# A change to a kernel

A Trainium2 kernel in raw Bass. Each change is traced through the code before it is run; then its result is given, and at the end why.

## The inputs

From the reference program:

~~~python
kernel_name = 'mk_vit_tower_d1_tok_img1024_r4_5d6909'
~~~

The reference program's inputs, by name, type and shape:

~~~text
x: float32 [16, 3, 96, 96]
L0_tok_W: float32 [768, 256]
L0_tok_b: float32 [256]
L0_tok_class_token: float32 [1, 1, 256]
L0_tok_pos_emb: float32 [1, 37, 256]
L0_attn_w_qkv: float32 [256, 768]
L0_attn_w_o: float32 [256, 256]
L0_ffn_w_queries: float32 [256, 256]
L0_ffn_keys: float32 [4, 128, 2, 32]
L0_ffn_down_embed: float32 [4096, 256]
L0_ffn_up_embed: float32 [4096, 256]
L0_ffn_w_gate: float32 [512, 256]
L0_ffn_w_up: float32 [512, 256]
L0_ffn_w_down: float32 [256, 512]
~~~

## The kernel

This version passes the check below. Parts that the changes do not touch are left out, as marked.

~~~python
import concourse.bass as bass
from concourse import mybir
from contextlib import ExitStack
F32 = mybir.dt.float32
F16 = mybir.dt.float16
F32R = mybir.dt.float32r
BF16 = mybir.dt.bfloat16
U32 = mybir.dt.uint32
ALU = mybir.AluOpType
ACT = mybir.ActivationFunctionType
AX = mybir.AxisListType
B, CIN, IMG, PATCH = 16, 3, 96, 16
SIDE = IMG // PATCH
D = 256
S = SIDE * SIDE + 1
T = B * S
KC_TOK = CIN * PATCH * PATCH // 128
DC = D // 128
H, DK = 16, 16
QR = 32
RT = 128 // QR
HR = H // RT
PER = 111 // S
GROUPS = [(b, min(PER, B - b)) for b in range(0, B, PER)]
ROWS = PER * S
FULL = B // PER
LEFT = B - FULL * PER
PAIRS = H // 2
FH, NK, FN, TOPK = 4, 128, 32, 8
SLOTS = FH * TOPK
E = 4096
EX = E // NK
INTER = 512
IC = INTER // 128
Q = 4
TT = 32
TILES = -(-T // 128)
TP = TILES * 128
BANK = 512
HALF = T // 2
ACT_HEADS = (1, 2)
POOL_HEADS = (3,)
SEGS = [4, 4, 4, 4, 16]
ROUND = 8
RING = 4
SPLITS = 4
EPS = 1e-5
WSCALE = float(2 ** 14)
NEG = -1e30
C_ID = 0
C_COS = C_ID + 128
C_SIN = C_COS + S
C_CAUSAL = C_SIN + S
C_HEAD = C_CAUSAL + S
C_PAR = C_HEAD + HR
C_IOTA = C_PAR + 2 * DK
C_QUAD = C_IOTA + 128
C_ALL = C_QUAD + Q
def valid(j):
    return min(TT, (T - j * 128) // Q)
def vit_tower(nc, patches, w_tok, pos_rows, add_rows, w_qkv, w_o, wq_t, keys_bd, down_t, up_e,
              gate_t, up_t, wdown_t, consts, out):
    ctx = ExitStack()
    with ctx:
        def sb(name, shape, dt=F32):
            return ctx.enter_context(nc.sbuf_tensor(name, shape, dt))
        def sem(name):
            return ctx.enter_context(nc.semaphore(name))
        con = sb("con", [128, C_ALL])
        ident = con[:, C_ID:C_ID + 128]
        ident_h = sb("ident_h", [128, 128], BF16)
        causal_h = sb("causal_h", [128, S], BF16)
        slot_a_words = RING * 2 * Q * EX * ROUND // 2
        w_words = DC * D + 2 * FH * NK + 2 * TP
        late = sb("late", [128, max(slot_a_words, w_words)])
        A = late[:, 0:slot_a_words].bitcast(F16).rearrange("p (i c a x t) -> p i c a x t", i=RING, c=ROUND // 2, a=2 * Q, x=EX)
        w_at = [0]
        def late_part(*dims):
            width = dims[0] * dims[1]
            w_at[0] += width
            return late[:, w_at[0] - width:w_at[0]].rearrange("p (a b) -> p a b", a=dims[0])
        wqT = late_part(DC, D)
        keysBD = late_part(2, FH * NK).rearrange("p a (h k) -> p a h k", h=FH)
        qT = late_part(2, TP)
        downT = sb("downT", [128, IC, D])
        ue = sb("ue", [128, EX, D])
        rows = sb("rows", [128, TILES * D])
        hnT = rows[:, 0:DC * T].rearrange("p (k t) -> p k t", k=DC)
        resid = rows[:, :].rearrange("p (j d) -> p j d", j=TILES)
        actT = sb("actT", [128, IC, T])
        de = sb("de", [128, 2, DC, 256])
        de_hi = sb("de_hi", [128, SPLITS, DC, 256], F32R)
        de_lo = sb("de_lo", [128, SPLITS, DC, 256], F32R)
        gate_hi = sb("gate_hi", [128, DC, INTER], F32R)
        gate_lo = sb("gate_lo", [128, DC, INTER], F32R)
        hn_hi = sb("hn_hi", [128, DC, T], F32R)
        hn_lo = sb("hn_lo", [128, DC, T], F32R)
        big = sb("big", [128, EX * T])
        sil = big[:, :].rearrange("p (e t) -> p e t", e=EX)
        at = 0
        def part(width):
            nonlocal at
            at += width
            assert at <= EX * T
            return big[:, at - width:at]
        tok_words = KC_TOK * (T + D)
        early = part(max(tok_words, 2 * B * HR * S))
        patchT = early[:, 0:KC_TOK * T].rearrange("p (k t) -> p k t", k=KC_TOK)
        wtok = early[:, KC_TOK * T:tok_words].rearrange("p (k n) -> p k n", k=KC_TOK)
        kexp = early[:, 0:2 * B * HR * S].rearrange("p (a b h s) -> p a b h s", a=2, b=B, h=HR)
        slot_words = max(14 * D, RING * ROUND * 128 // 2)
        slots_base = nc.sbuf_base
        slots = sb("slots", [128, slot_words])
        slots_h = slots[:, :].bitcast(F16)
        R = slots_h[:, 0:RING * ROUND * 128].rearrange("p (i c y t) -> p i c y t", i=RING, c=ROUND // 2, y=128)
# ... lines 116 to 131 left out
        pT = part(2 * PAIRS * ROWS).rearrange("p (g c r) -> p g c r", g=2, c=PAIRS)
        rot_at = at - 2 * H * S - 2 * PAIRS * ROWS
        rot = big[:, rot_at:rot_at + 4 * T].rearrange("p (i t) -> p i t", i=4)
        oT = part(2 * 2 * ROWS).rearrange("p (g a r) -> p g a r", g=2, a=2)
# ... lines 136 to 140 left out
        red = sb("red", [128, 3, H])
        top = sb("top", [128, 2, FH, TOPK])
        topi = sb("topi", [128, 2, FH, TOPK], U32)
        topf = sb("topf", [128, 2, FH, TOPK])
        cand = sb("cand", [128, FH, TOPK, TOPK])
        best = sb("best", [128, FH, TOPK])
        besti = sb("besti", [128, FH, TOPK], U32)
        sel = sb("sel", [128, 2, FH, TOPK], U32)
        self_ = sb("self_", [128, 2, FH, TOPK])
        pick = sb("pick", [128, 2, FH, TOPK])
        oneh = sb("oneh", [128, FH, TOPK, TOPK])
        iota_rep = sb("iota_rep", [128, 128, 2], F16)
        over = sb("over", [128, FH, TOPK])
        ex = sb("ex", [128, TILES, FH, TOPK])
        den = sb("den", [128, TILES, FH])
        pack = sb("pack", [128, TILES, 4, SLOTS], F16)
        packT = sb("packT", [128, TILES, 4, TT], F16)
        eqx = sb("eqx", [128, ROUND // 2, EX, 2], F16)
        wsel = sb("wsel", [128, TILES, TT // 2, 2, Q, 2], F16)
        fin = xn
        sg = slots[:, 6 * D:6 * D + T]
        kT = slots[:, 0:DC * T].rearrange("p (a t) -> p a t", a=DC)
        ps = ctx.enter_context(nc.psum_tensor("ps", [128, 8, 512], F32))
        def flat(bank, width):
            return ps[:, bank:bank + 2, :].rearrange("p a c -> p (a c)")[:, 0:width]
        def halves(tile):
            return tile.rearrange("p (a t) -> p a t", a=2)
        h_dram = nc.dram_tensor("h_scratch", (T, D), F32, kind="Internal").ap()
        ld_con, ld_pos = sem("ld_con"), sem("ld_pos")
        ld_x = [sem(f"ld_x{k}") for k in range(KC_TOK)]
        ld_wtok = [sem(f"ld_wtok{k}") for k in range(KC_TOK)]
        ld_qkv, ld_wo, ld_nat, ld_ue = sem("ld_qkv"), sem("ld_wo"), sem("ld_nat"), sem("ld_ue")
        ld_de = [sem("ld_de0"), sem("ld_de1")]
        ld_res, st_h = sem("ld_res"), sem("st_h")
        st_out = [sem("st_out0"), sem("st_out1")]
        var_ready, rstd_ready = sem("var_ready"), sem("rstd_ready")
        dve_chain, pool_chain = sem("dve_chain"), sem("pool_chain")
        s_const, s_zero = sem("s_const"), sem("s_zero")
        ld_gate, ld_upw, ld_down = sem("ld_gate"), sem("ld_upw"), sem("ld_down")
        act_gated, gated_lo = sem("act_gated"), sem("gated_lo")
        pe_emb, xn_ready, pe_xn, xnT_ready = sem("pe_emb"), sem("xn_ready"), sem("pe_xn"), sem("xnT_ready")
        kexp_pool, q_ready, pe_qk, rope_done, kT_ready, kexp_dve, kexp_act = (
            sem("kexp_pool"), sem("q_ready"), sem("pe_qk"), sem("rope_done"), sem("kT_ready"), sem("kexp_dve"), sem("kexp_act"))
        pe_vT, vT_ready, pe_v, v_dve, v_act = sem("pe_vT"), sem("vT_ready"), sem("pe_v"), sem("v_dve"), sem("v_act")
# ... lines 185 to 187 left out
        hn_ready, pe_hn, hnT_ready, hn_lo_ready, h_ready = (
            sem("hn_ready"), sem("pe_hn"), sem("hnT_ready"), sem("hn_lo_ready"), sem("h_ready"))
        pe_q, qT_ready, pe_sim, sim_read = sem("pe_q"), sem("qT_ready"), sem("pe_sim"), sem("sim_read")
        pe_gate, pe_gu, gate_act, gu_done = (
            sem("pe_gate"), sem("pe_gu"), sem("gate_act"), sem("gu_done"))
# ... lines 193 to 195 left out
        pe_p, g_ready, pe_out, fin_ready = sem("pe_p"), sem("g_ready"), sem("pe_out"), sem("fin_ready")
        rounds = [(j, t0, min(ROUND, valid(j) - t0)) for j in range(TILES) for t0 in range(0, valid(j), ROUND)]
        NG = len(GROUPS)
        NG_BANKS = 6
        def load_experts(queue, e2, slot):
            queue.dma_start(de[:, slot, :, :],
                            down_t[:, e2 * 256:(e2 + 1) * 256].rearrange("(k p) n -> p k n", p=128)
                            ).then_inc(ld_de[slot], 16)
        block = ctx.enter_context(nc.Block())
        @block.sync
        def _(sp):
            for k in range(KC_TOK):
                sp.dma_start(patchT[:, k, :], patches[k * 128:(k + 1) * 128, :]).then_inc(ld_x[k], 16)
            sp.dma_start(posful[:, :], pos_rows).then_inc(ld_pos, 16)
            sp.dma_start(addend[:, :], add_rows).then_inc(ld_pos, 16)
            sp.dma_start(wqkv[:, :, :], w_qkv.rearrange("(k p) n -> p k n", p=128)).then_inc(ld_qkv, 16)
            sp.dma_start(wo[:, :, :], w_o.rearrange("(k p) n -> p k n", p=128)).then_inc(ld_wo, 16)
            sp.dma_start(wqT, wq_t.rearrange("(k p) n -> p k n", p=128)).then_inc(ld_nat, 16)
            sp.dma_start(keysBD.rearrange("p a h k -> p a (h k)"), keys_bd.rearrange("a p n -> p a n")).then_inc(ld_nat, 16)
            for e2 in range(2):
                load_experts(sp, e2, e2)
            sp.dma_start(downT[:, :, :], wdown_t.rearrange("(c p) n -> p c n", p=128)).then_inc(ld_down, 16)
            sp.wait_ge(pe_v, B // 2)
            sp.dma_start(gate_raw, gate_t.rearrange("(k p) n -> p k n", p=128)).then_inc(ld_gate, 16)
            sp.dma_start(up_raw, up_t.rearrange("(k p) n -> p k n", p=128)).then_inc(ld_upw, 16)
            for gi, (b0, n) in enumerate(GROUPS):
                sp.wait_ge(h_ready, gi + 1)
                sp.dma_start(h_dram[b0 * S:(b0 + n) * S, :], h[0:n * S, gi, :]).then_inc(st_h, 16)
            up_v = up_e.rearrange("(e p) n -> p e n", p=128)
            w = EX // 4
            def load_up(c):
                sp.wait_ge(pe_wo, NG)
                sp.dma_start(ue[:, c * w:(c + 1) * w, :], up_v[:, c * w:(c + 1) * w, :]).then_inc(ld_ue, 16)
            for e2 in range(2, EX // 2):
                sp.wait_ge(split_ready, 2 * (e2 - 1))
                load_experts(sp, e2, e2 % 2)
                if e2 % 4 == 1:
                    load_up(e2 // 4 - 1)
            load_up(3)
            sp.wait_ge(st_h, 16 * NG)
            sp.wait_ge(pe_s, EX)
            for j in range(TILES):
                r = Q * valid(j)
                sp.dma_start(resid[0:r, j, :], h_dram[j * 128:j * 128 + r, :]).then_inc(ld_res, 16)
            for j in range(TILES):
                r = Q * valid(j)
                sp.wait_ge(fin_ready, j + 1)
                sp.dma_start(out[j * 128:j * 128 + r, :], fin[0:r, j % 2, :]).then_inc(st_out[j % 2], 16)
            for i in range(2):
                sp.wait_ge(st_out[i], 16 * len(range(i, TILES, 2)))
        @block.gpsimd
        def _(pool):
            nc.gpsimd.memset(nhalf[:, :], -0.5).then_inc(pool_chain, 1)
            nc.gpsimd.memset(qpad, 0.0).then_inc(s_zero, 1)
            nc.gpsimd.memset(qT[:, :, (TILES - 1) * 128:TP], 0.0).then_inc(s_zero, 1)
            def rstd(i, gi):
                r = GROUPS[gi][1] * S
                pool.wait_ge(var_ready, i + 1)
                nc.gpsimd.tensor_scalar(veps[0:r, :], mv[0:r, 1:2], EPS, None, ALU.add).then_inc(pool_chain, 1)
                pool.wait_ge(pool_chain, i + 2)
                nc.gpsimd.tensor_tensor(rs[0:r, :], veps[0:r, :], nhalf[0:r, :], ALU.pow).then_inc(rstd_ready, 1)
            for gi in range(NG):
                rstd(gi, gi)
            for a in range(2):
                pool.wait_ge(kT_ready, a + 1)
                for hh in POOL_HEADS:
                    head = con[:, C_HEAD + hh:C_HEAD + hh + 1].unsqueeze(2).broadcast_to([128, B, S])
                    nc.gpsimd.tensor_tensor(kexp[:, a, :, hh, :], kT[:, a, :].rearrange("p (b s) -> p b s", s=S),
                                            head, ALU.mult).then_inc(kexp_pool, 1)
            for i in range(EX // 2):
# ... lines 266 to 276 left out
        def _(act):
            for k in range(KC_TOK):
                act.dma_start(wtok[:, k, :], w_tok[k * 128:(k + 1) * 128, :]).then_inc(ld_wtok[k], 16)
            act.dma_start(con[:, :], consts[:, :]).then_inc(ld_con, 16)
            act.wait_ge(ld_con, 16)
# ... lines 282 to 285 left out
            def xn_copy(gi):
                b0, n = GROUPS[gi]
                act.wait_ge(pe_xn, gi + 1)
                r = n * S
                nc.scalar.copy(xnT[:, :, b0 * S:b0 * S + r],
                               ps[:, 6 + gi % 2, 0:2 * r].rearrange("p (k t) -> p k t", k=2)).then_inc(xnT_ready, 1)
            for gi in range(NG):
                xn_copy(gi)
            def gated_copy(u):
                if u == 0:
                    act.wait_ge(ld_gate, 16)
                if u == 2:
                    act.wait_ge(ld_upw, 16)
                src, dst = ((gate_raw, gate_hi), (up_raw, up_hi))[u // 2]
                nc.scalar.copy(dst[:, u % 2, :], src[:, u % 2, :]).then_inc(act_gated, 1)
            def spread(a):
                act.wait_ge(kT_ready, a + 1)
                for hh in ACT_HEADS:
                    nc.scalar.mul(kexp[:, a, :, hh, :], kT[:, a, :].rearrange("p (b s) -> p b s", s=S),
                                  con[:, C_HEAD + hh:C_HEAD + hh + 1]).then_inc(kexp_act, 1)
            for c in range(DC):
                act.wait_ge(pe_vT, c + 1)
# ... lines 308 to 312 left out
            def values(u):
                act.wait_ge(pe_v, u + 1)
                for e in range(2):
                    nc.scalar.mul(
                        vblk[0:2 * S, 2 * u:2 * u + 2, :].rearrange("p b (c e d) -> p (b c) e d", e=2, d=DK)[:, :, e],
                        ps[0:2 * S, 4 + u % 4, :].rearrange("p (c e d) -> p c e d", e=2, d=DK)[:, :, e],
                        con[0:2 * S, C_PAR + e * DK:C_PAR + e * DK + 1]).then_inc(v_act, 1)
            def exponentials(gi):
                r = GROUPS[gi][1] * S
                act.wait_ge(sc_sub, gi + 1)
                nc.scalar.activation(pr[0:r, gi % 2], pr[0:r, gi % 2], ACT.Exp,
                                     scale=DK ** -0.5).then_inc(exp_done, 1)
            def hn_copy(gi):
                b0, n = GROUPS[gi]
                r = n * S
                act.wait_ge(pe_hn, gi + 1)
                for dst in (hnT, hn_hi):
                    nc.scalar.copy(dst[:, :, b0 * S:b0 * S + r],
                                   ps[:, 6, 256:256 + 2 * r].rearrange("p (k t) -> p k t", k=2)).then_inc(hnT_ready, 1)
# ... lines 332 to 360 left out
            for p in range(2):
                act.wait_ge(pe_q, p + 1)
                nc.scalar.copy(qT[:, p, 0:BANK], ps[:, 2 + 2 * p, :]).then_inc(qT_ready, 1)
                nc.scalar.copy(qT[:, p, BANK:TP].rearrange("p (q t) -> p q t", q=Q)[:, :, 0:valid(TILES - 1)],
                               ps[:, 3 + 2 * p, 0:T - BANK].rearrange("p (q t) -> p q t", q=Q)).then_inc(qT_ready, 1)
            e = 0
            act.wait_ge(st_h, 16 * NG)
            for j, seg in enumerate(SEGS):
                for i in range(seg):
                    if j == TILES - 1 and i == 5:
                        act.wait_ge(lg_ready, TILES)
                        nc.scalar.activation(ex[:, :, :, :], ex[:, :, :, :], ACT.Exp).then_inc(lg_exp, 1)
                    act.wait_ge(pe_s, e + 1)
# ... lines 374 to 381 left out
        def _(dve):
            counts, newest = {}, []
            def chain(ins, then=dve_chain):
                counts[then] = counts.get(then, 0) + 1
                ins.then_inc(then, 1)
                newest[:] = [(then, counts[then])]
            def behind():
                dve.wait_ge(*newest[0])
            norms = [0]
            def norm(rows, src, dst, then):
                norms[0] += 1
                behind()
                chain(nc.vector.bn_stats(stats[0:rows, :], src))
                behind()
                chain(nc.vector.bn_aggr(mv[0:rows, :], stats[0:rows, :]), var_ready)
                dve.wait_ge(rstd_ready, norms[0])
                behind()
                chain(nc.vector.tensor_scalar(dst, src, mv[0:rows, 0:1], rs[0:rows, :],
                                              ALU.subtract, ALU.mult), then)
            dve.wait_ge(ld_pos, 16 * 2)
            chain(nc.vector.tensor_tensor(posful[0:ROWS, :], posful[0:ROWS, :], addend[0:ROWS, :], ALU.add))
            for gi, (b0, n) in enumerate(GROUPS):
                r = n * S
                dve.wait_ge(pe_emb, gi + 1)
                behind()
                chain(nc.vector.tensor_tensor(h[0:r, gi, :], ps[0:r, gi, 0:D], posful[0:r, :], ALU.add))
                if gi >= 2:
                    dve.wait_ge(pe_xn, gi - 1)
                norm(r, h[0:r, gi, :], xn[0:r, gi % 2, :], xn_ready)
            cosb = con[:, C_COS:C_COS + S].unsqueeze(1).unsqueeze(1).broadcast_to([128, 2, B // 2, S])
            sinb = con[:, C_SIN:C_SIN + S].unsqueeze(1).unsqueeze(1).broadcast_to([128, 2, B // 2, S])
            def rotate(t):
                dve.wait_ge(pe_qk, t + 1)
                for i, (odd, table) in enumerate(((0, cosb), (1, sinb), (0, sinb), (1, cosb))):
                    src = ps[:, 4 * t + odd:4 * t + 4:2, 0:HALF].rearrange("p a (b s) -> p a b s", s=S)
                    behind()
                    chain(nc.vector.tensor_tensor(rot[:, i, :].rearrange("p (a b s) -> p a b s", a=2, s=S),
                                                  src, table, ALU.mult), rope_done if i == 3 else dve_chain)
                behind()
# ... lines 421 to 424 left out
            rotate(1)
            dve.wait_ge(s_zero, 1)
            for a, (i, op) in enumerate(sides):
                window = qpad[:, a, :].rearrange("p (i x) -> p i x", i=PER)[:, :, 0:FULL * ROWS]
# ... lines 429 to 441 left out
            def values(u):
                dve.wait_ge(pe_v, u + 1)
                chain(nc.vector.tensor_tensor(
                    vblk[0:2 * S, 2 * u:2 * u + 2, :].rearrange("p b (c d) -> p (b c) d", d=2 * DK),
                    ps[0:2 * S, 4 + u % 4, :].rearrange("p (c d) -> p c d", d=2 * DK), par, ALU.mult), v_dve)
            def softmax_front(gi):
                r = GROUPS[gi][1] * S
                dve.wait_ge(pe_sc, gi + 1)
                if gi >= 2:
                    dve.wait_ge(pe_pT, gi - 1)
                sc = ps[0:r, 0:RT, 0:HR * S].rearrange("p a (h s) -> p a h s", s=S)
                behind()
                chain(nc.vector.tensor_reduce(red[0:r, 0, :].rearrange("p (a h) -> p a h", a=RT), sc, AX.X, ALU.max))
                behind()
                chain(nc.vector.tensor_tensor(pr[0:r, gi % 2].rearrange("p (a h) s -> p a h s", a=RT), sc,
                                              red[0:r, 0, :].rearrange("p (a h) -> p a h", a=RT).unsqueeze(3)
                                              .broadcast_to([r, RT, HR, S]), ALU.subtract), sc_sub)
            def softmax_back(gi):
                r = GROUPS[gi][1] * S
                dve.wait_ge(exp_done, gi + 1)
                behind()
                chain(nc.vector.tensor_reduce(red[0:r, 1, :], pr[0:r, gi % 2], AX.X, ALU.add))
                behind()
                chain(nc.vector.reciprocal(red[0:r, 2, :], red[0:r, 1, :]))
                behind()
                chain(nc.vector.tensor_tensor(pr[0:r, gi % 2], pr[0:r, gi % 2],
                                              red[0:r, 2, :].unsqueeze(2).broadcast_to([r, H, S]), ALU.mult),
                      prob_ready)
            def hidden(gi):
                r = GROUPS[gi][1] * S
                dve.wait_ge(pe_wo, gi + 1)
                behind()
                chain(nc.vector.tensor_tensor(h[0:r, gi, :], ps[0:r, 7, 0:D], h[0:r, gi, :], ALU.add), h_ready)
                if gi >= 2:
                    dve.wait_ge(pe_hn, gi - 1)
                norm(r, h[0:r, gi, :], xn[0:r, gi % 2, :], hn_ready)
            def gated_rest(u):
                dve.wait_ge(act_gated, u + 1)
                raw, hi, lo = ((gate_raw, gate_hi, gate_lo), (up_raw, up_hi, up_lo))[u // 2]
                behind()
                chain(nc.vector.tensor_tensor(lo[:, u % 2, :], raw[:, u % 2, :], hi[:, u % 2, :].bitcast(F32),
                                              ALU.subtract), gated_lo)
# ... lines 484 to 495 left out
                    gated_rest(0)
                    gated_rest(1)
                hidden(gi - 1)
            hidden(NG - 1)
            gated_rest(2)
            gated_rest(3)
            for groups in (range(NG - 1), range(NG - 1, NG)):
                dve.wait_ge(hnT_ready, 2 * (groups.stop))
                cols = slice(groups.start * ROWS, min(T, groups.stop * ROWS))
                chain(nc.vector.tensor_tensor(hn_lo[:, :, cols], hnT[:, :, cols], hn_hi[:, :, cols].bitcast(F32),
                                              ALU.subtract), hn_lo_ready)
            iota8 = con[:, C_IOTA:C_IOTA + TOPK]
            def by_pairs(row):
                return row.rearrange("p (c t) -> p c t", t=2)
            def build_slots(i):
                j, t0, w = rounds[i]
                c = w // 2
                if i == 0:
                    dve.wait_ge(pe_sim, 2 * TILES)
                    dve.wait_ge(pe_gu, IC)
                if i >= RING:
                    dve.wait_ge(pe_p, i - RING + 1)
                s_i = i % RING
                behind()
                chain(nc.vector.tensor_tensor(eqx[:, 0:c], iota_rep[:, 0:EX, :].unsqueeze(1).broadcast_to([128, c, EX, 2]),
                                              by_pairs(packT[:, j, 0, t0:t0 + w]).unsqueeze(2)
                                              .broadcast_to([128, c, EX, 2]), ALU.is_equal))
                chain(nc.vector.tensor_tensor(R[:, s_i, 0:c], iota_rep[:, :, :].unsqueeze(1).broadcast_to([128, c, 128, 2]),
                                              by_pairs(packT[:, j, 1, t0:t0 + w]).unsqueeze(2)
                                              .broadcast_to([128, c, 128, 2]), ALU.is_equal))
                behind()
                chain(nc.vector.tensor_tensor(
                    A[:, s_i, 0:c],
                    eqx[:, 0:c].unsqueeze(2).broadcast_to([128, c, 2 * Q, EX, 2]),
                    wsel[:, j, t0 // 2:t0 // 2 + c].rearrange("p c a q t -> p c (a q) t").unsqueeze(3)
                    .broadcast_to([128, c, 2 * Q, EX, 2]), ALU.mult), slots_ready)
            for j in range(TILES):
                for p in range(2):
                    dve.wait_ge(pe_sim, 2 * j + p + 1)
                    simv = ps[:, 6 + p, :].rearrange("p (h k) -> p h k", h=FH)
                    behind()
                    for hh in range(FH):
                        chain(nc.vector.max(top[:, p, hh, :], simv[:, hh, :]))
                    behind()
                    for hh in range(FH):
                        chain(nc.vector.max_index(topi[:, p, hh, :], top[:, p, hh, :], simv[:, hh, :]),
                              sim_read if hh == FH - 1 else dve_chain)
                behind()
                chain(nc.vector.tensor_copy(topf[:, :, :, :], topi[:, :, :, :]))
                chain(nc.vector.tensor_tensor(cand[:, :, :, :],
                                              top[:, 0].unsqueeze(3).broadcast_to([128, FH, TOPK, TOPK]),
                                              top[:, 1].unsqueeze(2).broadcast_to([128, FH, TOPK, TOPK]), ALU.add))
                behind()
                cf = cand[:, :, :, :].rearrange("p h i j -> p h (i j)")
                for hh in range(FH):
                    chain(nc.vector.max(best[:, hh, :], cf[:, hh, :]))
                behind()
                for hh in range(FH):
                    chain(nc.vector.max_index(besti[:, hh, :], best[:, hh, :], cf[:, hh, :]))
                chain(nc.vector.tensor_tensor(ex[:, j], best[:, :, :],
                                              best[:, :, 0:1].broadcast_to([128, FH, TOPK]), ALU.subtract), lg_ready)
                behind()
                chain(nc.vector.tensor_scalar(sel[:, 0], besti[:, :, :], 3, None, ALU.logical_shift_right))
                chain(nc.vector.tensor_scalar(sel[:, 1], besti[:, :, :], TOPK - 1, None, ALU.bitwise_and))
# ... lines 560 to 573 left out
                behind()
                chain(nc.vector.tensor_scalar(over[:, :, :], pick[:, 0], float(EX), float(NK - 1), ALU.is_ge, ALU.mult))
                chain(nc.vector.tensor_scalar(pack[:, j, 0, :].rearrange("p (h k) -> p h k", h=FH), pick[:, 0],
                                              float(EX - 1), None, ALU.min))
                behind()
                chain(nc.vector.tensor_tensor(pack[:, j, 1, :].rearrange("p (h k) -> p h k", h=FH), pick[:, 1],
                                              over[:, :, :], ALU.max))
                if j < IC:
                    dve.wait_ge(gate_act, j + 1)
                    dve.wait_ge(pe_gu, j + 1)
                    chain(nc.vector.scalar_tensor_tensor(halves(actT[:, j, :]), halves(sg), WSCALE,
                                                         ps[:, 4:6, 0:HALF], ALU.mult, ALU.mult), gu_done)
            dve.wait_ge(lg_exp, 1)
            exf = ex[:, :, :, :].rearrange("p j h k -> p (j h) k")
            denf = den[:, :, :].rearrange("p j h -> p (j h)")
# ... lines 589 to 592 left out
            chain(nc.vector.scalar_tensor_tensor(exf, exf, WSCALE,
                                                 denf.unsqueeze(2).broadcast_to([128, TILES * FH, TOPK]),
                                                 ALU.mult, ALU.mult))
            behind()
# ... lines 597 to 603 left out
            behind()
            own = con[:, C_QUAD:C_QUAD + Q].unsqueeze(1).unsqueeze(3).broadcast_to([128, TT // 2, Q, 2])
            for j in range(TILES):
                for a in range(2):
# ... lines 608 to 610 left out
            for i in range(RING):
                build_slots(i)
            dve.wait_ge(sil_ready, EX)
            n_p = 0
            def finish(j):
                v = valid(j)
                dve.wait_ge(pe_out, j + 1)
                if j == 0:
                    dve.wait_ge(ld_res, 16 * TILES)
                if j >= 2:
                    dve.wait_ge(st_out[j % 2], 16 * (j // 2))
                chain(nc.vector.scalar_tensor_tensor(fin[0:Q * v, j % 2, :], ps[0:Q * v, 4 + j % 2, 0:D],
                                                     1.0 / WSCALE, resid[0:Q * v, j, :], ALU.mult, ALU.add),
                      fin_ready)
            for i, (j, t0, w) in enumerate(rounds):
                dve.wait_ge(pe_p, i + 1)
                pv = flat(2 * (i % 2), Q * EX * w).rearrange("p (t q e) -> p q e t", e=EX, q=Q)
                dst = sil[:, :, j * 128:j * 128 + Q * valid(j)].rearrange("p e (q t) -> p q e t", q=Q)
# ... lines 629 to 640 left out
        def _(pe):
            mm, tr = nc.tensor.matmul, nc.tensor.transpose
            def rows_T(gi, ready, bank, done, col=0):
                r = GROUPS[gi][1] * S
                pe.wait_ge(ready, gi + 1)
                for k in range(DC):
                    last = tr(ps[:, bank, col + k * r:col + (k + 1) * r], xn[0:r, gi % 2, k * 128:(k + 1) * 128],
                              ident[0:r, 0:r])
                last.then_inc(done, 1)
            for k in range(KC_TOK):
                pe.wait_ge(ld_x[k], 16)
                pe.wait_ge(ld_wtok[k], 16)
                for gi, (b0, n) in enumerate(GROUPS):
# ... lines 654 to 656 left out
                    if k == KC_TOK - 1:
                        last.then_inc(pe_emb, 1)
            pe.wait_ge(ld_con, 16)
            for gi in range(NG - 1):
# ... lines 661 to 663 left out
            def rope_input(t, a, odd):
                base = (D, 0)[t]
                for k in range(DC):
                    last = mm(ps[:, 4 * t + 2 * a + odd, 0:HALF], wqkv[:, k, base + odd:base + D:2],
                              xnT[:, k, a * HALF:(a + 1) * HALF], start=(k == 0), stop=(k == DC - 1))
                return last
# ... lines 670 to 682 left out
            for c in range(DC):
                for a in range(2):
                    for k in range(DC):
                        last = mm(ps[:, 2 * c + a, 0:HALF], wqkv[:, k, 2 * D + c * 128:2 * D + (c + 1) * 128],
                                  xnT[:, k, a * HALF:(a + 1) * HALF], start=(k == 0), stop=(k == DC - 1))
                last.then_inc(pe_vT, 1)
            def values(u):
                for i in range(2):
                    b = 2 * u + i
                    for c in range(DC):
                        last = tr(ps[0:2 * S, 4 + u % 4, i * D + c * 128:i * D + (c + 1) * 128],
                                  vT[:, c, b, :, :].rearrange("p two s -> p (two s)"), ident)
                last.then_inc(pe_v, 1)
            def scores(gi):
                b0, n = GROUPS[gi]
# ... lines 698 to 703 left out
                for b in range(n):
                    w0 = (b * FULL + gi) * ROWS
                    for a in range(2):
                        for i in range(RT):
                            own = slice(QR * i, QR * (i + 1))
                            last = mm(ps[0:r, i, 0:HR * S],
                                      qpad[own, a, w0:w0 + r] if gi < FULL else q_left[own, a, :],
                                      kexp[own, a, b0 + b].rearrange("p h s -> p (h s)"),
                                      start=False, stop=(a == 1 and b == n - 1))
                last.then_inc(pe_sc, 1)
            def probs_T(gi):
                r = GROUPS[gi][1] * S
                pe.wait_ge(prob_ready, gi + 1)
                if gi >= 1:
                    pe.wait_ge(pT_ready, gi)
                for c in range(PAIRS):
                    last = tr(ps[0:2 * S, 4 + c // 4, (c % 4) * r:(c % 4 + 1) * r],
                              pr[0:r, gi % 2, 2 * c:2 * c + 2, :].rearrange("p h s -> p (h s)"), ident[0:r, 0:r])
                last.then_inc(pe_pT, 1)
            def attend(gi):
                b0, n = GROUPS[gi]
# ... lines 725 to 729 left out
                for i in range(n):
                    for c in range(PAIRS):
                        p0 = 32 * (c % 4)
                        col = 128 * (c // 4) + i * S
                        last = mm(ps[p0:p0 + 32, 6, col:col + S],
                                  vblk[0:2 * S, b0 + i, 32 * c:32 * c + 32],
                                  pT[0:2 * S, gi % 2, c, i * S:(i + 1) * S], start=True, stop=True,
                                  tile_position=(0, p0))
                last.then_inc(pe_o, 1)
            def project(gi):
                r = GROUPS[gi][1] * S
                pe.wait_ge(oT_ready, gi + 1)
                if gi >= 1:
                    pe.wait_ge(h_ready, gi)
                for k in range(DC):
                    last = mm(ps[0:r, 7, 0:D], oT[:, gi % 2, k, 0:r], wo[:, k, :], start=(k == 0),
                              stop=(k == DC - 1))
                last.then_inc(pe_wo, 1)
            pe.wait_ge(vT_ready, 4)
            pe.wait_ge(rope_done, 2)
# ... lines 750 to 771 left out
                if gi + 2 < NG:
                    scores(gi + 2)
                attend(gi)
                project(gi)
                if gi >= 1:
                    rows_T(gi - 1, hn_ready, 6, pe_hn, 256)
            pe.wait_ge(hnT_ready, 2 * (NG - 1))
            rows_T(NG - 1, hn_ready, 6, pe_hn, 256)
            pe.wait_ge(hnT_ready, 2 * NG)
            pe.wait_ge(ld_nat, 16 * 2)
            for p in range(2):
                for a in range(2):
                    for k in range(DC):
                        cols = (slice(0, BANK), slice(BANK, T))[a]
                        last = mm(ps[:, 2 + 2 * p + a, 0:cols.stop - cols.start], wqT[:, k, p * 128:(p + 1) * 128],
                                  hnT[:, k, cols],
                                  start=(k == 0), stop=(k == DC - 1))
                last.then_inc(pe_q, 1)
            def sims(j, p):
                if j >= 1:
                    pe.wait_ge(sim_read, 2 * (j - 1) + p + 1)
                mm(ps[:, 6 + p, :], qT[:, p, j * 128:(j + 1) * 128],
                   keysBD[:, p, :, :].rearrange("p h k -> p (h k)"), start=True, stop=True).then_inc(pe_sim, 1)
            pe.wait_ge(qT_ready, 2)
            def gated(bank, w, c, done):
                hi, lo = w
                for a in range(2):
                    parts = [(wt, src, k) for k in range(DC) for wt, src in ((hi, hn_hi), (hi, hn_lo), (lo, hn_hi))]
                    for n, (wt, src, k) in enumerate(parts):
                        last = mm(ps[:, bank + a, 0:HALF], wt[:, k, c * 128:(c + 1) * 128],
                                  src[:, k, a * HALF:(a + 1) * HALF], start=(n == 0), stop=(n == len(parts) - 1))
                last.then_inc(done, 1)
            pe.wait_ge(hn_lo_ready, 2)
            e = 0
            for j, seg in enumerate(SEGS):
                for i in range(seg):
                    if j >= 1 and i < 2:
                        pe.wait_ge((gate_act, gu_done)[i], j)
                    if e % 2 == 0:
                        pe.wait_ge(split_ready, 2 * (e // 2 + 1))
                    if e >= 2:
                        pe.wait_ge(sil_ready, e - 1)
                    if e == 1:
                        pe.wait_ge(qT_ready, 4)
                    for a in range(2):
                        parts = [(half, src, k) for k in range(DC)
                                 for half, src in ((de_hi, hn_hi), (de_hi, hn_lo), (de_lo, hn_hi))]
                        own = slice(128 * (e % 2), 128 * (e % 2) + 128)
                        for n, (half, src, k) in enumerate(parts):
                            last = mm(ps[:, 2 + 2 * (e % 2) + a, 0:HALF], half[:, (e // 2) % SPLITS, k, own],
                                      src[:, k, a * HALF:(a + 1) * HALF], start=(n == 0), stop=(n == len(parts) - 1))
                    last.then_inc(pe_s, 1)
                    if e == 1:
                        sims(0, 0)
                        sims(0, 1)
                    e += 1
                if j < IC:
                    pe.wait_ge(sil_ready, e - 1)
                    if j == 0:
                        pe.wait_ge(gated_lo, 2 * DC)
                    gated(2, (gate_hi, gate_lo), j, pe_gate)
                    pe.wait_ge(sil_ready, e)
                    gated(4, (up_hi, up_lo), j, pe_gu)
                if j + 1 < TILES:
                    sims(j + 1, 0)
                    sims(j + 1, 1)
            n_p = 0
            def experts(j, lo, hi, n_g):
                v = valid(j)
                acc = ps[0:Q * v, 4 + j % 2, 0:D]
                if lo == 0:
                    if j == 0:
                        pe.wait_ge(sil_ready, EX)
                        pe.wait_ge(ld_ue, 16 * 4)
                        pe.wait_ge(ld_down, 16)
                    if j >= 2:
                        pe.wait_ge(fin_ready, j - 1)
                    for c in range(IC):
                        mm(acc, actT[:, c, j * 128:j * 128 + Q * v], downT[:, c, :], start=(c == 0), stop=False)
                    pe.wait_ge(g_ready, n_g)
                for e in range(lo, hi):
                    last = mm(acc, sil[:, e, j * 128:j * 128 + Q * v], ue[:, e, :], start=False, stop=(e == EX - 1))
                if hi == EX:
                    last.then_inc(pe_out, 1)
            for j in range(TILES):
                n_g, done = n_p, 0
                n_r = -(-valid(j) // ROUND)
                for i in range(n_r):
# ... lines 860 to 869 left out
                    for t in range(w):
                        dense = flat(2 * (n_p % 2), 2 * BANK)[:, Q * EX * t:Q * EX * (t + 1)]
                        for a in range(2):
                            last = mm(dense, R[:, n_p % RING, t // 2, :, t % 2],
                                      A[:, n_p % RING, t // 2, Q * a:Q * (a + 1), :, t % 2]
                                      .rearrange("p q x -> p (q x)"),
                                      start=(a == 0), stop=(a == 1))
                    last.then_inc(pe_p, 1)
                    n_p += 1
            experts(TILES - 1, 0, EX, n_p)
def constants():
    import numpy as np
    c = np.zeros((128, C_ALL), np.float32)
    c[:, C_ID:C_ID + 128] = np.eye(128)
    half = DK // 2
    freq = (1.0 / np.float32(10000.0) ** (np.arange(half, dtype=np.float32) / half)).astype(np.float32)
    ang = (np.arange(S, dtype=np.float32)[None, :] * freq[:, None]).astype(np.float32)
    pair = np.arange(128) % half
    c[:, C_COS:C_COS + S] = np.cos(ang)[pair]
    c[:, C_SIN:C_SIN + S] = np.sin(ang)[pair]
    row = np.arange(128) % S
    c[:, C_CAUSAL:C_CAUSAL + S] = np.where(np.arange(S)[None, :] <= row[:, None], 0.0, NEG)
    c[:, C_HEAD:C_HEAD + HR] = np.arange(HR)[None, :] == (np.arange(128) % QR // half)[:, None]
    c[:, C_PAR:C_PAR + 2 * DK] = (np.arange(2 * DK) // DK)[None, :] == (np.arange(128) // S)[:, None]
    c[:, C_IOTA:C_IOTA + 128] = np.arange(128)[None, :]
    c[:, C_QUAD:C_QUAD + Q] = np.arange(Q)[None, :] == (np.arange(128) // SLOTS)[:, None]
    return c
def layouts(x, w_tok, b_tok, cls_tok, pos, w_qkv, w_o, w_queries, keys, down_e, up_e, w_gate, w_up, w_down):
    import numpy as np
    cells = x.reshape(B, CIN, SIDE, PATCH, SIDE, PATCH).transpose(1, 3, 5, 0, 2, 4).reshape(CIN * PATCH * PATCH, B, S - 1)
    patches = np.zeros((CIN * PATCH * PATCH, B, S), x.dtype)
    patches[:, :, 1:] = cells
    pos_rows = np.zeros((128, D), x.dtype)
    add_rows = np.zeros((128, D), x.dtype)
    pos_rows[0:ROWS] = np.tile(pos[0], (PER, 1))
    add_rows[0:ROWS] = b_tok[None, :]
    add_rows[0:ROWS:S] = cls_tok[0]
    keys_bd = np.zeros((2, FH, FN, FH, NK), x.dtype)
    for hh in range(FH):
        keys_bd[:, hh, :, hh, :] = keys[hh].transpose(1, 2, 0)
    return {"patches": patches.reshape(CIN * PATCH * PATCH, T), "w_tok": w_tok, "pos_rows": pos_rows,
            "add_rows": add_rows, "w_qkv": w_qkv, "w_o": w_o, "wq_t": w_queries.T,
            "keys_bd": keys_bd.reshape(2, FH * FN, FH * NK), "down_t": down_e.T, "up_e": up_e,
            "gate_t": w_gate.T, "up_t": w_up.T, "wdown_t": w_down.T}
_INS = ["x", "L0_tok_W", "L0_tok_b", "L0_tok_class_token", "L0_tok_pos_emb", "L0_attn_w_qkv", "L0_attn_w_o",
        "L0_ffn_w_queries", "L0_ffn_keys", "L0_ffn_down_embed", "L0_ffn_up_embed", "L0_ffn_w_gate",
        "L0_ffn_w_up", "L0_ffn_w_down"]
def kernel(**inputs):
    import numpy as _np
    import concourse.bacc as _bacc
    from concourse.bass_utils import run_bass_kernel_spmd as _run
    nc = _bacc.Bacc("TRN2", target_bir_lowering=False, num_devices=1)
    arrays, args = {}, []
    for name, a in layouts(*(_np.asarray(inputs[n]) for n in _INS)).items():
        a = _np.ascontiguousarray(a)
        arrays[f"in_{name}"] = a
        args.append(nc.dram_tensor(f"in_{name}", a.shape, mybir.dt.from_np(a.dtype), kind="ExternalInput").ap())
    c = constants()
    arrays["in_consts"] = c
    args.append(nc.dram_tensor("in_consts", c.shape, F32, kind="ExternalInput").ap())
    out = nc.dram_tensor("out_0", (T, D), F32, kind="ExternalOutput").ap()
    vit_tower(nc, *args, out)
    r = _run(nc, [arrays], core_ids=[0])
    return r.results[0]["out_0"].reshape(B, S, D)
~~~

## The check

Each version is built for the chip and then run in the instruction-level simulator with its race detector on. The run must end, and the outputs must be finite and agree with the reference within bounds. A version can fail by a data race, a semaphore race, a deadlock, NaN or inf, wrong values, a read of memory that it has not written, or a refusal by the build. The simulator fills memory that was never written with NaN and refuses most reads of bytes that still belong to an earlier tile.

## Change 1, to the kernel above

~~~diff
--- before.py
+++ after.py
@@ -43,6 +43,7 @@
 SEGS = [4, 4, 4, 4, 16]
 ROUND = 8
 RING = 4
+SIM_BANKS = (0, 1, 6, 7)
 SPLITS = 4
 EPS = 1e-5
 WSCALE = float(2 ** 14)
@@ -58,7 +59,7 @@
 C_ALL = C_QUAD + Q
 def valid(j):
     return min(TT, (T - j * 128) // Q)
-def vit_tower(nc, patches, w_tok, pos_rows, add_rows, w_qkv, w_o, wq_t, keys_bd, down_t, up_e,
+def vit_tower(nc, patches, w_tok, pos_rows, add_rows, w_qkv, w_o, wq_t, keys_t, down_t, up_e,
               gate_t, up_t, wdown_t, consts, out):
     ctx = ExitStack()
     with ctx:
@@ -71,7 +72,7 @@
         ident_h = sb("ident_h", [128, 128], BF16)
         causal_h = sb("causal_h", [128, S], BF16)
         slot_a_words = RING * 2 * Q * EX * ROUND // 2
-        w_words = DC * D + 2 * FH * NK + 2 * TP
+        w_words = DC * D + 2 * NK + 2 * TP
         late = sb("late", [128, max(slot_a_words, w_words)])
         A = late[:, 0:slot_a_words].bitcast(F16).rearrange("p (i c a x t) -> p i c a x t", i=RING, c=ROUND // 2, a=2 * Q, x=EX)
         w_at = [0]
@@ -80,7 +81,7 @@
             w_at[0] += width
             return late[:, w_at[0] - width:w_at[0]].rearrange("p (a b) -> p a b", a=dims[0])
         wqT = late_part(DC, D)
-        keysBD = late_part(2, FH * NK).rearrange("p a (h k) -> p a h k", h=FH)
+        keysT = late_part(2, NK)
         qT = late_part(2, TP)
         downT = sb("downT", [128, IC, D])
         ue = sb("ue", [128, EX, D])
@@ -163,6 +164,9 @@
         ps = ctx.enter_context(nc.psum_tensor("ps", [128, 8, 512], F32))
         def flat(bank, width):
             return ps[:, bank:bank + 2, :].rearrange("p a c -> p (a c)")[:, 0:width]
+        def similar(j, p, hh):
+            at = NK * (2 * (j % 2) + p)
+            return ps[:, SIM_BANKS[hh], at:at + NK]
         def halves(tile):
             return tile.rearrange("p (a t) -> p a t", a=2)
         h_dram = nc.dram_tensor("h_scratch", (T, D), F32, kind="Internal").ap()
@@ -211,7 +215,7 @@
             sp.dma_start(wqkv[:, :, :], w_qkv.rearrange("(k p) n -> p k n", p=128)).then_inc(ld_qkv, 16)
             sp.dma_start(wo[:, :, :], w_o.rearrange("(k p) n -> p k n", p=128)).then_inc(ld_wo, 16)
             sp.dma_start(wqT, wq_t.rearrange("(k p) n -> p k n", p=128)).then_inc(ld_nat, 16)
-            sp.dma_start(keysBD.rearrange("p a h k -> p a (h k)"), keys_bd.rearrange("a p n -> p a n")).then_inc(ld_nat, 16)
+            sp.dma_start(keysT, keys_t.rearrange("a p n -> p a n")).then_inc(ld_nat, 16)
             for e2 in range(2):
                 load_experts(sp, e2, e2)
             sp.dma_start(downT[:, :, :], wdown_t.rearrange("(c p) n -> p c n", p=128)).then_inc(ld_down, 16)
@@ -532,13 +536,12 @@
             for j in range(TILES):
                 for p in range(2):
                     dve.wait_ge(pe_sim, 2 * j + p + 1)
-                    simv = ps[:, 6 + p, :].rearrange("p (h k) -> p h k", h=FH)
                     behind()
                     for hh in range(FH):
-                        chain(nc.vector.max(top[:, p, hh, :], simv[:, hh, :]))
+                        chain(nc.vector.max(top[:, p, hh, :], similar(j, p, hh)))
                     behind()
                     for hh in range(FH):
-                        chain(nc.vector.max_index(topi[:, p, hh, :], top[:, p, hh, :], simv[:, hh, :]),
+                        chain(nc.vector.max_index(topi[:, p, hh, :], top[:, p, hh, :], similar(j, p, hh)),
                               sim_read if hh == FH - 1 else dve_chain)
                 behind()
                 chain(nc.vector.tensor_copy(topf[:, :, :, :], topi[:, :, :, :]))
@@ -788,10 +791,13 @@
                                   start=(k == 0), stop=(k == DC - 1))
                 last.then_inc(pe_q, 1)
             def sims(j, p):
-                if j >= 1:
-                    pe.wait_ge(sim_read, 2 * (j - 1) + p + 1)
-                mm(ps[:, 6 + p, :], qT[:, p, j * 128:(j + 1) * 128],
-                   keysBD[:, p, :, :].rearrange("p h k -> p (h k)"), start=True, stop=True).then_inc(pe_sim, 1)
+                if j >= 2:
+                    pe.wait_ge(sim_read, 2 * (j - 2) + p + 1)
+                for hh in range(FH):
+                    own = slice(FN * hh, FN * (hh + 1))
+                    last = mm(similar(j, p, hh), qT[own, p, j * 128:(j + 1) * 128], keysT[own, p, :],
+                              start=True, stop=True)
+                last.then_inc(pe_sim, 1)
             pe.wait_ge(qT_ready, 2)
             def gated(bank, w, c, done):
                 hi, lo = w
@@ -904,12 +910,10 @@
     pos_rows[0:ROWS] = np.tile(pos[0], (PER, 1))
     add_rows[0:ROWS] = b_tok[None, :]
     add_rows[0:ROWS:S] = cls_tok[0]
-    keys_bd = np.zeros((2, FH, FN, FH, NK), x.dtype)
-    for hh in range(FH):
-        keys_bd[:, hh, :, hh, :] = keys[hh].transpose(1, 2, 0)
+    keys_t = keys.transpose(2, 0, 3, 1).reshape(2, FH * FN, NK)
     return {"patches": patches.reshape(CIN * PATCH * PATCH, T), "w_tok": w_tok, "pos_rows": pos_rows,
             "add_rows": add_rows, "w_qkv": w_qkv, "w_o": w_o, "wq_t": w_queries.T,
-            "keys_bd": keys_bd.reshape(2, FH * FN, FH * NK), "down_t": down_e.T, "up_e": up_e,
+            "keys_t": keys_t, "down_t": down_e.T, "up_e": up_e,
             "gate_t": w_gate.T, "up_t": w_up.T, "wdown_t": w_down.T}
 _INS = ["x", "L0_tok_W", "L0_tok_b", "L0_tok_class_token", "L0_tok_pos_emb", "L0_attn_w_qkv", "L0_attn_w_o",
         "L0_ffn_w_queries", "L0_ffn_keys", "L0_ffn_down_embed", "L0_ffn_up_embed", "L0_ffn_w_gate",
~~~

### Trace

1. The hunks, in order.
- `SIM_BANKS = (0, 1, 6, 7)`: new constant, four PSUM banks.
- Signature: `keys_bd` becomes `keys_t`.
- `w_words`: the keys part shrinks from `2 * FH * NK` to `2 * NK`; sizes `late`.
- `keysT = late_part(2, NK)` replaces `keysBD`; `qT` moves down inside `late`.
- `similar(j, p, hh)`: 128 columns of bank `SIM_BANKS[hh]` at `NK * (2 * (j % 2) + p)`.
- The key DMA now fills `keysT`; still `ld_nat`, 16.
- VectorE `max` and `max_index` read `similar(j, p, hh)`; `pe_sim`, `sim_read` unchanged.
- `sims`: four matmuls over 32 partitions each, one `pe_sim` increment, and the `sim_read` wait looks back two tiles instead of one.
- `layouts`: `keys_t` of shape (2, 128, 128).

2. Constants. S = 37, T = 592, TILES = 5, TP = 640, DC = 2, EX = 32, IC = 4, FH = 4, FN = 32, NK = 128, HALF = 296.

3. Space in `late`. `slot_a_words` = 4·2·4·32·8/2 = 4096. `w_words` was 512 + 1024 + 1280 = 2816 and is now 512 + 256 + 1280 = 2048. The maximum stays 4096, so the allocation is the same. `wqT` holds words 0..511, `keysT` 512..767, `qT` 768..2047. The memset and the ScalarE copies write `qT` by name, so they move with it. `A` aliases all of it, and `build_slots(0)` waits `pe_sim >= 2 * TILES` = 10; `sims` still increments once per call, ten calls.

4. Layout. The old code used `keys[hh].transpose(1, 2, 0)` as (2, FN, NK), so `keys` is (FH, NK, 2, FN). `transpose(2, 0, 3, 1)` gives (2, FH, FN, NK); row `hh*32 + f` of half p holds head hh's keys. `keysT[own, p, :]` against `qT[own, p, ...]` contracts the same 32 rows that the block-diagonal matrix selected. The DMA shapes agree: [128, 2, 128] on both sides. `pe.wait_ge(ld_nat, 16 * 2)` precedes the first read.

5. Legality of the new matmuls. Both operands start at partition 0, 32, 64 or 96, K = 32, M = 128, N = 128, float32, output inside one bank. These are four row tiles. The Trainium skill, "PSUM — Partial Sum Buffer", states that different row tiles may not write one bank at the same time. Within a call hh selects banks 0, 1, 6, 7, all different; across calls each bank is always written by the same row tile. `start=True` clears bits over the bank, not data, and no group accumulates there, so the neighbouring columns survive.

6. Are banks 0 and 1 free? Their earlier printed users are the score reads in `softmax_front`, which feed `prob_ready`, which TensorE waited on for every group long before. The bank choice in the ScalarE readers of `pe_s` and `pe_gate`, and the wait before the `flat(0, ...)` matmuls, are left out. The printed expert and gate matmuls write banks 2 to 5 only. `build_slots(0)` runs on VectorE behind the whole top-k loop, so `slots_ready` comes after the last `similar` read.

7. Completion signal. `last.then_inc(pe_sim, 1)` sits on the hh = 3 matmul only. The Trainium skill, "TensorE: Matmul & The Clock Gate", says matmuls end in program order, which makes one increment on the last tile sound. `dve.wait_ge(pe_sim, 2 * j + p + 1)` therefore covers all four writes of call (j, p).

8. Reuse of the same bytes. Columns: (0,0) 0..127, (0,1) 128..255, (1,0) 256..383, (1,1) 384..511, (2,0) 0..127 again. `sims(2, 0)` waits `sim_read >= 1`, posted by the last `max_index` of (0,0). `sims(3, 1)` waits 4, posted by (1,1). `sims(4, 1)` waits 6, posted by (2,1), columns 128..255. By address every overwrite follows its read. The values waited on are lower than before, so no cycle is added.

9. Sharing of a bank. In the passing code half p owned bank 6 + p whole, and the write of (j, p) waited for the read of (j−1, p), the only reader of that bank. Now every call writes all four banks on all 128 partitions, and every read touches all four. Can TensorE write a bank while VectorE reads it?
- First trip: at e == 1, `sims(0, 0)` then `sims(0, 1)` with no wait between them, since j < 2.
- `sims(0, 0)` ends: `pe_sim` = 1. VectorE passes `wait_ge(pe_sim, 1)` and issues `max` on bank 0, columns 0..127, then banks 1, 6, 7.
- `sims(0, 1)` writes bank 0, columns 128..255, then banks 1, 6, 7. VectorE has not waited for `pe_sim` = 2, and TensorE has not waited for `sim_read`.
- Is VectorE held elsewhere? Its previous printed work is the `hn_lo` subtraction, and TensorE passed `hn_lo_ready >= 2` before e = 0. VectorE is already parked on `pe_sim`. `behind()` waits only on VectorE's own newest instruction.
No semaphore orders the read of (0,0) against the write of (0,1). The same PSUM page states that a TensorE write and a VectorE read in one bank and quadrant collide even at disjoint columns, and that guarding must go by bank, not by address.

10. Later trips. After segment 0, `sims(1, 0)` and `sims(1, 1)` have no `sim_read` wait. Indirect order? The waits on `gate_act`, `gu_done` apply from j ≥ 1 and come after these calls; `sil_ready` comes from ScalarE. So tile 1's writes are unordered against tile 0's reads in the same banks. For j = 2 the waits on `gu_done >= 1` do order tile 0, but `gu_done` = 2 is waited on only in segment 2, after `sims(2, p)`, so tile 1's reads stay open, and (2,1) again follows (2,0) directly. The last pair, (4,0) and (4,1), repeats the pattern.

11. Semaphore counts. `sim_read` gets ten increments from one engine, `pe_sim` ten from one engine; every waited value names one increment.

12. Weighing. Space, layout, values, byte reuse and counts close. The open build question is the inferred tile position for K = 32 float32 operands, which match the allowed start partitions in step 5. The fault that stands is the unordered TensorE write and VectorE read in banks 0, 1, 6, 7, first at `sims(0, 1)` against the `max` of (0,0). The missing order holds on every schedule; the bytes are disjoint, so a detector working only by address would let it through with right values. The forecast is a PSUM bank conflict reported as a data race.

Verdict before the run: it fails with a data race (chance of passing: 30 in 100).

### Result

The version failed with a data race.

~~~text
PsumBankConflict: PSUM bank conflict (core 0): DVE READ(ps) and the earlier PE WRITE(ps) both use PSUM bank 0, partitions 0-31, and nothing orders them: the earlier instruction is PE instruction #493 and engine DVE is only synchronized with PE instructions through #492.
Prior Instruction I-1834 :  PE Matmult out=[dt.float32@ps_set+128:[[4096, 128], [1, 128]]] in=[dt.float32@late_set+640:[[4096, 32], [1, 128]], dt.float32@late_set+1408:[[4096, 32], [1, 128]]] start_tensor_calc=True stop_tensor_calc=True tile_size=(32, 128) tile_position=(0, 0) 
Current Instruction I-738 : DVE Max wait:S[hn_lo_ready]>=2 out=[dt.float32@top_set:[[64, 128], [1, 8]]] in=[dt.float32@ps_set:[[4096, 128], [1, 128]]]  update:S[dve_chain]++1
~~~

## Trying a fix

Step 9 found this: PE #493, out at ps_set+128, is the hh = 0 matmul of sims(0, 1); DVE Max I-738 reads columns 0..127 of bank 0 for (0, 0), covered only through #492. Step 10's later pairs need the same order by whole tile.

~~~diff
--- before.py
+++ after.py
@@ -536,5 +536,5 @@
             for j in range(TILES):
                 for p in range(2):
-                    dve.wait_ge(pe_sim, 2 * j + p + 1)
+                    dve.wait_ge(pe_sim, 2 * (j + 1))
                     behind()
                     for hh in range(FH):
@@ -792,6 +792,6 @@
                 last.then_inc(pe_q, 1)
             def sims(j, p):
-                if j >= 2:
-                    pe.wait_ge(sim_read, 2 * (j - 2) + p + 1)
+                if j >= 1 and p == 0:
+                    pe.wait_ge(sim_read, 2 * j)
                 for hh in range(FH):
                     own = slice(FN * hh, FN * (hh + 1))
~~~

VectorE starts tile j only after both halves are written, and TensorE starts tile j only after both halves of tile j - 1 are read, so the four banks change hands whole. The values 2 * (j + 1) and 2 * j were both reached in the passing kernel at p = 1; `sims(j, 1)` waits for no read of tile j, and the reads of tile j - 1 need no write of tile j, so no cycle appears. Counts and space stay. What remains is a user of banks 0 and 1 in left-out lines, or the 32-row matmuls' values. Chance of passing: 88 in 100.

The patched version passed the check.

The run confirms that alternating TensorE and VectorE by whole tile closes the reported conflict, and that no second fault appears; the patched version was not run on a chip. The patch cures the fault. It gives up the overlap of reading (j, 0) while (j, 1) is written, and the two-tile lookback, so the `j % 2` column ranges are no longer needed. Neither wait was tested alone. The forecast's left-out users of banks 0 and 1 raised nothing.

## Why change 1 failed

The rule is in the message and in the Trainium skill, "PSUM — Partial Sum Buffer": two engines on one bank and 32-partition quadrant must be ordered, even at disjoint columns. Before the change, bank `6 + p` held the similarity results of half p alone, so one wait for its write and one for its read covered the bank.

A chip is exposed too (not run): that page reports such overlap raising `PSUM_COLLISION`, with readers mostly getting wrong data.

The trace in hindsight. Step 9 decided it. Step 6's "earlier printed users are the score reads" is false as a list: the embedding read `ps[0:r, gi, 0:D]`, `rotate` and the `pe_vT` matmuls also use banks 0 and 1. Step 6 left the ScalarE bank choices to left-out lines, and the patched version's pass shows no conflict there under this check. Step 10's "`sil_ready` comes from ScalarE" rests on an unprinted increment. The result settles both doubts of step 12: the build accepted `tile_size=(32, 128)`, and the detector works by bank and quadrant, not by address alone. The cross-tile overlap of step 10 was never reported, since the failing run stopped earlier; the patched wait `2 * j` closes it.

To carry over. When a change packs several matmul results into column ranges of one PSUM bank, check each wait per bank and quadrant rather than per address. Each TensorE write and each VectorE or ScalarE access in the same bank and quadrant must be ordered, one way or the other: the read waits for the write, or the write waits for the read.
